# A change to a kernel

A Trainium2 kernel in raw Bass. Each change is traced through the code before it is run; then its result is given, and at the end why.

## The inputs

The reference program's inputs, by name, type and shape:

~~~text
x: float32 [16, 128, 256]
ctx_1024: float32 [16, 128, 256]
L0_attn_Q_w: float32 [16, 256, 64]
L0_attn_Q_b: float32 [16, 64]
L0_attn_K_w: float32 [16, 256, 64]
L0_attn_K_b: float32 [16, 64]
L0_attn_V_w: float32 [16, 256, 64]
L0_attn_V_b: float32 [16, 64]
L0_attn_O_w: float32 [16, 64, 256]
L0_attn_O_b: float32 [256]
L0_xattn_Wq: float32 [256, 1024]
L0_xattn_Wkv: float32 [256, 2048]
L0_xattn_Wout: float32 [1024, 256]
L0_xattn_bout: float32 [256]
L0_ffn_gate_w: float32 [8, 256]
L0_ffn_up_w: float32 [8, 256, 256]
L0_ffn_up_b: float32 [8, 256]
L0_ffn_down_w: float32 [8, 256, 256]
L0_ffn_down_b: float32 [8, 256]
L0_ffn_sh_up_w: float32 [256, 256]
L0_ffn_sh_up_b: float32 [256]
L0_ffn_sh_down_w: float32 [256, 256]
L0_ffn_sh_down_b: float32 [256]
~~~

## The kernel

This version passes the check below. Parts that the changes do not touch are left out, as marked.

~~~python
from contextlib import ExitStack
import itertools
import concourse.bass as bass
from concourse import mybir
F32 = mybir.dt.float32
F32R = mybir.dt.float32r
U32 = mybir.dt.uint32
I32 = mybir.dt.int32
BF16 = mybir.dt.bfloat16
ALU = mybir.AluOpType
ACT = mybir.ActivationFunctionType
AX = mybir.AxisListType
P = 128
SEQS, S, D = 16, 128, 256
HEADS, DH = 16, 64
TOK = SEQS * S
KT = D // P
GROUP = 512
G = TOK // GROUP
GT = GROUP // P
QUADS = HEADS // 4
UNITS = QUADS * G
SLOTS = 2 * UNITS
SPG = 2 * QUADS
QW = 4 * DH
NX = 9
NE = 8
SCALE = DH ** -0.5
NEG = -1.0e30
EPS = 1e-5
ROOT_GUESS = float(0x5f3759df)
NEWTON = 3
WARM_UP = 12
INNER = HEADS * DH
IT = INNER // P
Q, K, V, O = range(4)
PARTS = (slice(Q, V), slice(V, O), slice(O, O + 1))
EARLY = 17
TILES = 2 * TOK // P + NE - 1
LATER = TILES - EARLY
XW = D + 2
ID, SECOND = D, D + 1
REGION = TOK + P
XG_ROWS = NE * REGION + P
Y_ROWS = 2 * TOK + TILES * P
UNUSED = 1.0e6
ROUND = 12582912.0
XR, YR = 4, 8
ALONE = 16
MIDDLE = (((G - 1) * 2 * GROUP - EARLY * P) + NE * (P - 1)) // P
PAD_AFTER = 9
STAGED = ((8, 0), (8, 1), (0, 0), (0, 1), (1, 0), (2, 0), (2, 1), (3, 0), (4, 0), (4, 1), (1, 1), (5, 0), (6, 0), (6, 1),
          (3, 1), (7, 0), (5, 1), (7, 1))
BOUT = NX
def slices(i, n):
    return slice(i * n, (i + 1) * n)
def decoder_program(nc, x, x_t, ctx_t_in, w_quads, w_cross, w_experts, w_gate, col_bias, row_bias, down_bias,
                    out):
    st = ExitStack()
    with st:
        def sb(name, shape, dt=F32):
            return st.enter_context(nc.sbuf_tensor(name, shape, dt))
        def sem(name):
            return st.enter_context(nc.semaphore(name))
# ... lines 65 to 68 left out
        w_hi = sb("w_hi", [P, NX, 2, KT * D], F32R)
        w_lo = sb("w_lo", [P, NX, 2, KT * D], F32R)
        qkv = sb("qkv", [P, 12 * GROUP])
        probs = sb("probs", [P, 2, 2, GROUP])
        probs_t = sb("probs_t", [P, 2, GROUP])
        ot_hi = sb("ot_hi", [P, 2, GROUP], F32R)
        ot_lo = sb("ot_lo", [P, 2, GROUP], F32R)
        rows = sb("rows", [P, NX + 1, D], F32R)
        sel = sb("sel", [P, 2, P], F32R)
        ex_raw = sb("ex_raw", [P, 2, KT * D])
        wvo = sb("wvo", [P, KT, D])
# ... lines 80 to 134 left out
        def quad_part(w, quad, part):
            return w[:, 2 * quad + part // 2, part % 2, :].rearrange("p (k n) -> p k n", k=KT)
        staged = w_raw[:, :, :, :].rearrange("p b a n -> p (b a n)")
        ctx_t = staged[:, 0:2 * GROUP].rearrange("p (k n) -> p k n", k=KT)
        x2_t = staged[:, 4 * GROUP:6 * GROUP].rearrange("p (k n) -> p k n", k=KT)
        rows_raw = staged[:, 0:(NX + 1) * D]
        late = staged[:, 6 * GROUP:8 * GROUP]
        n = TOK // P
# ... lines 143 to 167 left out
        xg_dram = nc.dram_tensor("xg_dram", (XG_ROWS, XW), F32).ap()
        y_dram = nc.dram_tensor("y_dram", (Y_ROWS, D), F32).ap()
        up_rows = nc.dram_tensor("up_rows", (2 * NX, P), F32).ap()
        bank = [st.enter_context(nc.psum_tensor(f"bank{i}", [P, GROUP], F32)) for i in range(8)]
# ... lines 172 to 178 left out
        route_bank = [bank[7]] * (G - 1) + [bank[6]]
        sup_bank = [bank[0:2], bank[2:4], bank[0:2], bank[6:8]]
        sdn_bank = [bank[4:6], bank[6:8], bank[2:4], bank[6:8]]
        t_up, t_down = bank[0:2], bank[2:4]
        def turn_slot(i):
            return (i < ALONE or i % 2 == 0)
        def last_in_turn_slot(i):
            return i - 1 if i < ALONE else i - 2 if i > ALONE + 1 else {ALONE: ALONE - 1, ALONE + 1: None}[i]
        t_x = [bank[4 if turn_slot(i) else 6][:, 0:D] for i in range(TILES)]
        t_h = [bank[5 if turn_slot(i) else 7][:, 0:D] for i in range(TILES)]
        in_xt = [sem(f"in_xt{b}") for b in range(G)]
        in_x = [sem(f"in_x{b}") for b in range(G)]
        in_xt0 = [sem(f"in_xt0_k{k}") for k in range(KT)]
        in_quad = [sem(f"in_quad_{n}") for n in "qkvo"]
        q_split, k_split, v_split = sem("q_split"), sem("k_split"), sem("v_split")
        table_ready = sem("table_ready")
        in_cols, in_bcast, in_cross = sem("in_cols"), sem("in_bcast"), sem("in_cross")
        in_raw = [[sem(f"in_raw_{n}{b}") for b in range(2)] for n in ("qk", "v", "o")]
        in_ex = [sem("in_ex0"), sem("in_ex1")]
        in_ctx = sem("in_ctx")
        consts_ready, blank_ready, tables_ready = sem("consts_ready"), sem("blank_ready"), sem("tables_ready")
        pool_step, pool_half = sem("pool_step"), sem("pool_half")
        xt_hi_ready, xt_ready, x_ready = sem("xt_hi_ready"), sem("xt_ready"), sem("x_ready")
        in_gate = sem("in_gate")
        wvo_step, wvo_ready = sem("wvo_step"), sem("wvo_ready")
        w_split = [sem("w_split_qk"), sem("w_split_v"), sem("w_split_o")]
        ex_split = sem("ex_split")
        proj_qk, proj_v, proj_o = sem("proj_qk"), sem("proj_v"), sem("proj_o")
        qk_ready, v_ready, o_added = sem("qk_ready"), sem("v_ready"), sem("o_added")
        scores, masked, exped = sem("scores"), sem("masked"), sem("exped")
        rsum_ready, probs_ready = sem("rsum_ready"), sem("probs_ready")
        transposed, pt_a, pt_b = sem("transposed"), sem("pt_a"), sem("pt_b")
        pv_done, ot_hi_ready, ot_ready = sem("pv_done"), sem("ot_hi_ready"), sem("ot_ready")
        dve_step = sem("dve_step")
        padded, pads_ready, cols_turned, cols_taken = (sem("padded"), sem("pads_ready"), sem("cols_turned"),
                                                       sem("cols_taken"))
        rows_zeroed, in_up_rows, in_rows, rows_ready = (sem("rows_zeroed"), sem("in_up_rows"), sem("in_rows"),
                                                        sem("rows_ready"))
        sel_col_ready, sel_ready = sem("sel_col_ready"), sem("sel_ready")
        cross_done, cross_added = sem("cross_done"), sem("cross_added")
        shift2_ready, x2_half = sem("shift2_ready"), sem("x2_half")
        x2_ready, x2_tp, x2_t_ready, x2_split = sem("x2_ready"), sem("x2_tp"), sem("x2_t_ready"), sem("x2_split")
        x2_hi_ready, x2_split_last = sem("x2_hi_ready"), sem("x2_split_last")
        logit_done, logits_taken = sem("logit_done"), sem("logits_taken")
        chosen_ready, rank_done, place_ready = sem("chosen_ready"), sem("rank_done"), sem("place_ready")
        id_ready, lists_ready, count_taken = sem("id_ready"), sem("lists_ready"), sem("count_taken")
        sent = [sem(f"sent{g}") for g in range(G)]
        up_done, silu_done, hid_hi_done, hid_ready = sem("up_done"), sem("silu_done"), sem("hid_hi_done"), sem("hid_ready")
        down_done, shared_added = sem("down_done"), sem("shared_added")
        in_xg = [sem(f"in_xg{b}") for b in range(XR)]
        xg_turned, xg_hi_ready, xg_ready = sem("xg_turned"), sem("xg_hi_ready"), sem("xg_ready")
        t_up_done, th_ready, th_turned = sem("t_up_done"), sem("th_ready"), sem("th_turned")
        hd_hi_ready, hd_ready = sem("hd_hi_ready"), sem("hd_ready")
        t_down_done, yt_ready = sem("t_down_done"), sem("yt_ready")
        y_sent = [sem(f"y_sent{b}") for b in range(YR)]
        in_y = [[sem(f"in_y{g}_{c}") for c in range(2)] for g in range(G)]
        shift_ready, exp_ready, x3_ready = sem("shift_ready"), sem("exp_ready"), sem("x3_ready")
        norm3_ready, norm3_last, x3_half = sem("norm3_ready"), sem("norm3_last"), sem("x3_half")
        guess_ready, root_step = sem("guess_ready"), sem("root_step")
        out_done = sem("out_done")
        block = st.enter_context(nc.Block())
        def v_bias(s):
            return cols[:, 2 * IT + 2 * s.qo + s.pp:2 * IT + 2 * s.qo + s.pp + 1]
        def three(pe, o, a_hi, a_lo, b_hi, b_lo, first, last):
            pe.matmul(o, a_hi, b_hi, start=first, stop=False)
            pe.matmul(o, a_hi, b_lo, start=False, stop=False)
            return pe.matmul(o, a_lo, b_hi, start=False, stop=last)
        class Slot:
            def __init__(s, p):
                s.p = p
                s.par = s.pp = p % 2
                s.unit = p // 2
                s.ub = s.unit % 2
# ... lines 252 to 260 left out
            def n(s, per_slot, c):
                return s.p * per_slot + c
            def u(s, per_unit, c):
                return s.unit * per_unit + c
        def all_slots(emit, behind):
            for p in range(SLOTS + 2):
                emit(Slot(p))
                for then in behind.get(p, ()):
                    then()
        def after(g, r):
            return SPG * g + SPG + 1 + r
        @block.sync
        def _(sp):
            def load_part(quad, i):
                part = PARTS[i]
                b = quad % 2
                sp.dma_start(w_raw[:, b, part, :].rearrange("p a (k n) -> p a k n", k=KT),
                             w_quads[quad, :, part, :, :]).then_inc(in_raw[i][b], 16)
            def load_xt(b):
                src = x_t[:, slices(b, GROUP)].rearrange("(k p) n -> p k n", p=P)
                sp.dma_start(xt_raw[b], src).then_inc(in_xt[b], 16)
            def load_x(b):
                sp.wait_ge(xt_ready, b + 1)
                sp.dma_start(xacc[:, slices(b, GT), 0:D], x[slices(b, GROUP), :].rearrange("(t p) d -> p t d", p=P)
                             ).then_inc(in_x[b], 16)
            def load_first(part):
                sp.dma_start(w_raw[:, 0, part, :].rearrange("p (k n) -> p k n", k=KT), w_quads[0, :, part, :, :]
                             ).then_inc(in_quad[part], 16)
            def load_cross(b):
                if b > 0:
                    sp.wait_ge(wvo_step, b)
                sp.dma_start(ex_raw[:, :, :], w_cross[b]).then_inc(in_cross, 16)
            def load_expert(i):
                e, half = STAGED[i]
                if i == 0:
                    sp.wait_ge(wvo_step, G)
                elif i >= 2:
                    sp.wait_ge(ex_split, i - 1)
                sp.dma_start(ex_raw[:, i % 2, :], w_experts[half, e, :, :]).then_inc(in_ex[i % 2], 16)
# ... lines 300 to 330 left out
            for a in range(2):
                up, low = 32 * a, 64 + 32 * a
                sp.dma_start(rows_raw[up:up + 1, 0:NX * D], up_rows.rearrange("(o c) p -> o (c p)", o=1)
                             ).then_inc(in_rows, 16)
                sp.dma_start(rows_raw[up:up + 1, NX * D:(NX + 1) * D], row_bias[D:2 * D].unsqueeze(0)
                             ).then_inc(in_rows, 16)
                sp.dma_start(rows_raw[low:low + 1, 0:NX * D], down_bias.rearrange("(o e) d -> o (e d)", o=1)
                             ).then_inc(in_rows, 16)
            sp.wait_ge(blank_ready, 1)
# ... lines 340 to 364 left out
            def load_y(g):
                src = y_dram[slices(g, 2 * GROUP), :].rearrange("(t p c) d -> c p t d", p=P, c=2)
                for c in range(2):
                    sp.dma_start(yg[g][c], src[c]).then_inc(in_y[g][c], 16)
# ... lines 369 to 385 left out
        def _(pool):
            nc.gpsimd.memset(ident[:, :], 0.0).then_inc(pool_step, 1)
            nc.gpsimd.memset(mask[:, :], 0.0).then_inc(pool_step, 1)
            pool.wait_ge(pool_step, 2)
            nc.gpsimd.affine_select(out=ident[:, :], in_=ident[:, :], compare_op=ALU.not_equal, fill=1.0, base=0,
                                    pattern=[[-1, P]], channel_multiplier=1).then_inc(consts_ready, 1)
            nc.gpsimd.affine_select(out=mask[:, :], in_=mask[:, :], compare_op=ALU.is_ge, fill=NEG, base=0,
                                    pattern=[[-1, P]], channel_multiplier=1).then_inc(consts_ready, 1)
            nc.gpsimd.iota(iota8[:, :, :], pattern=[[0, GT], [1, NE]], base=0, channel_multiplier=0,
                           allow_small_or_imprecise_dtypes=True).then_inc(consts_ready, 1)
            halves = 0
            def split(hi, lo, raw, done):
                nonlocal halves
                halves += 1
                nc.gpsimd.tensor_copy(hi, raw).then_inc(pool_half, 1)
                pool.wait_ge(pool_half, halves)
                nc.gpsimd.tensor_tensor(lo, raw, hi.bitcast(F32), ALU.subtract).then_inc(done, 1)
            def split_part(quad, i):
                b = quad % 2
                pool.wait_ge(in_raw[i][b], 16 * (quad // 2 + 1 if i == 2 else (quad + 1) // 2))
                part = PARTS[i]
                n = part.stop - part.start
                blk, at = 2 * quad + part.start // 2, part.start % 2
                split(w_hi[:, blk, at:at + n, :], w_lo[:, blk, at:at + n, :], w_raw[:, b, part, :], w_split[i])
            def split_expert(i):
                e, half = STAGED[i]
                unit = UNITS - QUADS + e // 2 + 1
                if e < NE and e % 2 == 0:
                    pool.wait_ge(proj_qk, 4 * unit)
                elif e < NE:
                    pool.wait_ge((proj_v, proj_o)[half], 2 * unit)
                pool.wait_ge(in_ex[i % 2], 16 * (i // 2 + 1))
                split(w_hi[:, e, half, :], w_lo[:, e, half, :], ex_raw[:, i % 2, :], ex_split)
            def add_ob(b):
                tile = xacc[:, slices(b, GT), 0:D]
                if b == 0:
                    pool.wait_ge(in_bcast, 16)
                pool.wait_ge(in_x[b], 16)
                nc.gpsimd.tensor_tensor(tile, tile, bcast[:, 0:D].unsqueeze(1).to_broadcast([P, GT, D]), ALU.add
                                        ).then_inc(x_ready, 1)
            def tables():
                nc.gpsimd.memset(ones_b[:, :], 1.0)
                nc.gpsimd.memset(before_b[:, :], 1.0)
                nc.gpsimd.memset(upto[:, :, :], 1.0)
                nc.gpsimd.iota(base_f[:, :], pattern=[[REGION, NE]], base=0, channel_multiplier=0,
                               allow_small_or_imprecise_dtypes=True)
                nc.gpsimd.iota(pad_base[:, :], pattern=[[REGION, NE]], base=0, channel_multiplier=0,
                               allow_small_or_imprecise_dtypes=True)
                nc.gpsimd.iota(tile_no[:, 0:EARLY], pattern=[[1, EARLY]], base=0, channel_multiplier=0,
                               allow_small_or_imprecise_dtypes=True)
                nc.gpsimd.iota(tile_no[:, EARLY:TILES], pattern=[[1, LATER]], base=0, channel_multiplier=0,
                               allow_small_or_imprecise_dtypes=True)
                nc.gpsimd.iota(tile_row[:, 0:EARLY], pattern=[[P, EARLY]], base=0, channel_multiplier=0,
                               allow_small_or_imprecise_dtypes=True)
                nc.gpsimd.iota(tile_row[:, EARLY:TILES], pattern=[[P, LATER]], base=0, channel_multiplier=0,
                               allow_small_or_imprecise_dtypes=True)
                nc.gpsimd.iota(spare_row[:, :], pattern=[[P, TILES]], base=2 * TOK, channel_multiplier=1,
                               allow_small_or_imprecise_dtypes=True).then_inc(pool_step, 1)
                pool.wait_ge(pool_step, 3)
                nc.gpsimd.affine_select(out=before_b[:, :], in_=before_b[:, :], compare_op=ALU.is_ge, fill=0.0, base=-1,
                                        pattern=[[1, P]], channel_multiplier=-1)
                nc.gpsimd.affine_select(out=upto[:, :, :], in_=upto[:, :, :], compare_op=ALU.is_ge, fill=0.0, base=0,
                                        pattern=[[1, 2 * NE], [-1, 2 * NE]], channel_multiplier=0)
                nc.gpsimd.affine_select(out=base_f[:, :], in_=base_f[:, :], compare_op=ALU.is_ge, fill=0.0, base=0,
                                        pattern=[[0, NE]], channel_multiplier=-1).then_inc(pool_step, 1)
                pool.wait_ge(pool_step, 4)
                nc.gpsimd.tensor_copy(base_b[:, :], base_f[:, :]).then_inc(tables_ready, 1)
            def number_rows():
                nc.gpsimd.iota(xacc[:, :, ID:ID + 1], pattern=[[2 * P, TOK // P], [0, 1]], base=0, channel_multiplier=2,
                               allow_small_or_imprecise_dtypes=True).then_inc(id_ready, 1)
            def split_rows():
                pool.wait_ge(in_rows, 96)
                nc.gpsimd.tensor_copy(rows[:, :, :], rows_raw.rearrange("p (e n) -> p e n", n=D)).then_inc(pool_step, 1)
                pool.wait_ge(pool_step, 5)
                nc.gpsimd.tensor_tensor(rows_raw, rows_raw, rows[:, :, :].rearrange("p e n -> p (e n)").bitcast(F32),
                                        ALU.subtract).then_inc(pool_step, 1)
                pool.wait_ge(pool_step, 6)
                for r in (32, 96):
                    nc.gpsimd.tensor_copy(rows[r:r + 1, :, :], rows_raw[r:r + 1, :].rearrange("p (e n) -> p e n", n=D)
                                          ).then_inc(rows_ready, 1)
                pool.wait_ge(rows_ready, 2)
            def x2_lo(g):
                for k in range(KT):
                    pool.wait_ge(x2_hi_ready, 2 * g + k + 1)
                    pool.wait_ge(x2_t_ready, 2 * g + k + 1)
                    nc.gpsimd.tensor_tensor(xt_lo[:, k, slices(g, GROUP)], x2_t[:, k, :],
                                            xt_hi[:, k, slices(g, GROUP)].bitcast(F32), ALU.subtract
                                            ).then_inc(x2_split, 1)
            def send(g, c):
                if c == 0:
                    if g == 0:
                        pool.wait_ge(id_ready, 1)
                    pool.wait_ge(place_ready, g + 1)
                i, j = divmod(c, GT)
                pool.indirect_dma_start(xg_dram, bass.IndirectOffsetOnAxis(ap=place[:, g, i, j:j + 1], axis=0),
                                        xacc[:, g * GT + j, :], None).then_inc(sent[g], 16)
            def send_in_slot(g, r):
                p = after(g, 7) + r
                pool.wait_ge(transposed, 2 * p - 1)
                send(g, 2 * r)
                pool.wait_ge(pv_done, p)
                send(g, 2 * r + 1)
            def send_y(i):
                pool.wait_ge(yt_ready, i + 1)
                pool.indirect_dma_start(y_dram, bass.IndirectOffsetOnAxis(ap=target[:, i:i + 1], axis=0),
                                        yt[:, i % YR, :], None).then_inc(y_sent[i % YR], 16)
            roots = 0
            def root(g):
                nonlocal roots
                def step(ins):
                    nonlocal roots
                    roots += 1
                    ins.then_inc(root_step, 1)
                    pool.wait_ge(root_step, roots)
                v, r, q = var_eps[:, g, :], rstd[:, g, :], root_sq[:, g, :]
                pool.wait_ge(guess_ready, g + 1)
                for _ in range(NEWTON):
                    step(nc.gpsimd.tensor_tensor(q, r, r, ALU.mult))
# ... lines 504 to 521 left out
            split_part(3, 2)
            nc.gpsimd.memset(rows_raw, 0.0).then_inc(rows_zeroed, 1)
            tables()
            add_ob(1)
# ... lines 526 to 546 left out
            send(2, 0)
            pool.wait_ge(pv_done, SLOTS - 1)
            send(2, 1)
            split_expert(16)
            send(2, 2)
            pool.wait_ge(pv_done, SLOTS)
            send(2, 3)
            split_expert(17)
            send(2, 4)
            for c in range(5, 2 * GT):
                pool.wait_ge(up_done, 2 * (c - 4))
                send(2, c)
            send(G - 1, 0)
# ... lines 560 to 566 left out
        def _(pe):
            def project_qk(part, pair, g, quad, o):
                for k in range(KT):
                    mm = three(pe, o, quad_part(w_hi, quad, part)[:, k, slices(pair, P)],
                               quad_part(w_lo, quad, part)[:, k, slices(pair, P)],
                               xt_hi[:, k, slices(g, GROUP)], xt_lo[:, k, slices(g, GROUP)], k == 0, k == KT - 1)
                mm.then_inc(proj_qk, 1)
            def project_v(half, g, quad, o):
                for j in range(2):
                    tok = slices(g * GT + half * 2 + j, P)
                    for k in range(KT):
                        mm = three(pe, o[:, slices(j, QW)], xt_hi[:, k, tok], xt_lo[:, k, tok],
                                   quad_part(w_hi, quad, V)[:, k, :], quad_part(w_lo, quad, V)[:, k, :],
                                   k == 0, k == KT - 1)
                mm.then_inc(proj_v, 1)
            def project_o(half, quad, o):
                for j in range(2):
                    tok = slices(half * 2 + j, P)
                    for k in range(KT):
                        mm = three(pe, o[:, slices(j, D)], ot_hi[:, k, tok], ot_lo[:, k, tok],
                                   quad_part(w_hi, quad, O)[:, k, :], quad_part(w_lo, quad, O)[:, k, :],
                                   k == 0, k == KT - 1)
                mm.then_inc(proj_o, 1)
            pe.wait_ge(consts_ready, 3)
            for _ in range(WARM_UP):
                pe.matmul(bank[0][:, 0:P], ident[:, :], ident[:, :], start=True, stop=True)
            pe.wait_ge(in_cols, 16)
            pe.transpose(bank[1][0:2 * NX, 0:P], cols[:, 3 * IT:3 * IT + 2 * NX], ident[:, :]).then_inc(cols_turned, 1)
# ... lines 595 to 606 left out
            def cross_weights(r):
                pe.wait_ge(in_cross, 16 * (r + 1))
                for i in range(2):
                    for m in range(KT):
                        mm = pe.matmul(bank[7][:, slices(m, D)], ex_raw[:, 0, i * D + m * P:i * D + (m + 1) * P],
                                       ex_raw[:, 1, slices(i, D)], start=(r == 0 and i == 0 and m == 0),
                                       stop=(r == G - 1 and i == 1), skip_group_check=True)
                mm.then_inc(wvo_step, 1)
            def slot(s):
# ... lines 616 to 646 left out
                def score():
                    pe.wait_ge(qk_ready, s.u(4, 4))
                    if s.p > 0:
                        pe.wait_ge(masked, s.n(8, 0))
                    for j in range(GT):
                        for h in range(2):
                            rows_h = slices(h, DH)
                            mm = pe.matmul(sc_bank[h][:, slices(j, P)], qt[s.ub][rows_h, s.pp, slices(j, P)],
                                           kt[s.ub][rows_h, s.pp, slices(j, P)], start=True, stop=True)
                            if j == GT - 1:
                                mm.then_inc(scores, 1)
                def turn(h):
                    pe.wait_ge(probs_ready, s.n(2, h - 1))
                    if s.p >= 2:
                        pe.wait_ge((pt_a, pt_b)[h], s.n(1, -1))
                    for j in range(GT):
                        mm = pe.transpose(tr_bank[h][:, slices(j, P)], probs[:, 1 - s.par, h, slices(j, P)], ident[:, :])
                    mm.then_inc(transposed, 1)
# ... lines 665 to 677 left out
                if s.back:
# ... lines 679 to 684 left out
                    for j in range(GT):
                        for h in range(2):
                            c = (1 - s.pp) * P + h * DH
                            mm = pe.matmul(pv_bank[slices(h, DH), slices(j, P)], vb[:, j, c:c + DH],
                                           probs_t[:, h, slices(j, P)], start=True, stop=True)
                    mm.then_inc(pv_done, 1)
                fill(3)
            def cross(g, half):
# ... lines 693 to 706 left out
                for j in range(2):
                    o = cross_bank[g][half][:, slices(j, D)]
                    pe.matmul(o, sel[:, 0, :], rows[:, BOUT, :], start=True, stop=False)
                    for k in range(KT):
                        mm = pe.matmul(o, ctx_t[:, k, slices(2 * half + j, P)], wvo[:, k, :],
                                       start=False, stop=(k == KT - 1))
                mm.then_inc(cross_done, 1)
            def x2_turn(g, k):
                if k == 0:
                    pe.wait_ge(x2_ready, g + 1)
                    if g == G - 1:
                        pe.wait_ge(x2_half, 1)
                        pe.wait_ge(silu_done, 6)
                elif g < G - 1:
                    pe.wait_ge(x2_t_ready, 2 * g + 1)
                for j in range(GT):
                    mm = pe.transpose(turn_bank[g][k][:, slices(j, P)], xacc[:, g * GT + j, slices(k, P)], ident[:, :])
                mm.then_inc(x2_tp, 1)
            def route(g):
                pe.wait_ge(in_gate, 16)
                pe.wait_ge(x2_t_ready, 2 * g + 2)
                if g == G - 1:
                    pe.wait_ge(shared_added, 4)
                for j in range(GT):
                    for k in range(KT):
                        mm = pe.matmul(route_bank[g][:, slices(j, NE)], x2_t[:, k, slices(j, P)], gate[:, k, :],
                                       start=(k == 0), stop=(k == KT - 1))
                mm.then_inc(logit_done, 1)
            def rank(g):
# ... lines 736 to 742 left out
                pe.matmul(o.rearrange("p (j e) -> p j e", j=GT), ones_b[:, :],
                          base_b[:, :].unsqueeze(1).to_broadcast([P, GT, NE]), start=True, stop=False)
                for t in range(g * GT):
                    pe.matmul(o.rearrange("p (j e) -> p j e", j=GT), ones_b[:, :],
                              chosen[:, t:t + 1, :].to_broadcast([P, GT, NE]), start=False, stop=False)
                for j in range(GT - 1):
                    n = GT - 1 - j
                    pe.matmul(o[:, (j + 1) * NE:].rearrange("p (j e) -> p j e", j=n), ones_b[:, :],
                              here[:, j:j + 1, :].to_broadcast([P, n, NE]), start=False, stop=False)
                mm = pe.matmul(o.rearrange("p (j e) -> p j e", j=GT), before_b[:, :], here, start=False, stop=True)
                if g >= G - 2:
                    for t in range(g * GT + GT):
                        mm = pe.matmul(fr_bank[:, GT * NE:GT * NE + NE], ones_b[:, :], chosen[:, t, :],
                                       start=(t == 0), stop=(t == g * GT + GT - 1))
                mm.then_inc(rank_done, 1)
            def shared_up(g):
                if g < G - 1:
                    pe.wait_ge(x2_split, 2 * g + 2)
                else:
                    pe.wait_ge(x2_split_last, 2)
                if g == 0:
                    pe.wait_ge(masked, 8 * SLOTS)
                    pe.wait_ge(ex_split, 2)
                elif g == 1:
                    pe.wait_ge(pt_a, SLOTS)
                    pe.wait_ge(pt_b, SLOTS)
                elif g == 2:
                    pe.wait_ge(silu_done, 2)
                else:
                    pe.wait_ge(logits_taken, G)
                    pe.wait_ge(place_ready, G)
                    pe.wait_ge(count_taken, 2)
                for m in range(2):
                    for k in range(KT):
                        c = slice(k * D + m * P, k * D + (m + 1) * P)
                        mm = three(pe, sup_bank[g][m][:, :], w_hi[:, NE, 0, c], w_lo[:, NE, 0, c],
                                   xt_hi[:, k, slices(g, GROUP)], xt_lo[:, k, slices(g, GROUP)], k == 0, k == KT - 1)
                    mm.then_inc(up_done, 1)
            def shared_down(g):
                pe.wait_ge(hid_ready, 2 * g + 2)
                if g == 0:
                    pe.wait_ge(o_added, 2 * UNITS)
                elif g == 1:
                    pe.wait_ge(cross_added, 2 * G)
                elif g == 2:
                    pe.wait_ge(silu_done, 4)
                for half in range(2):
                    for j in (2 * half, 2 * half + 1):
                        o = sdn_bank[g][half][:, slices(j % 2, D)]
                        pe.matmul(o, sel[:, 1, :], rows[:, NE, :], start=True, stop=False)
                        for k in range(KT):
                            tok = slice(g * GROUP + j * P, g * GROUP + (j + 1) * P)
                            mm = three(pe, o, xt_hi[:, k, tok], xt_lo[:, k, tok], w_hi[:, NE, 1, slices(k, D)],
                                       w_lo[:, NE, 1, slices(k, D)], False, k == KT - 1)
                    mm.then_inc(down_done, 1)
            def of_expert(w, e, half):
                return w[:, bass.ds(e, 1), half, :].rearrange("p e n -> p (e n)")
            def tile_turn_x(i):
                pe.wait_ge(in_xg[i % XR], 16 * (i // XR + 1))
                prior = last_in_turn_slot(i)
                if i == 0:
                    pe.wait_ge(shared_added, 2)
                elif prior is None:
                    pe.wait_ge(shared_added, 2 * G)
                else:
                    pe.wait_ge(xg_ready, prior + 1)
                for k in range(KT):
                    mm = pe.transpose(t_x[i][:, slices(k, P)], xg[:, i % XR, slices(k, P)], ident[:, :])
                mm.then_inc(xg_turned, 1)
            def tile_up(i, e):
                pe.wait_ge(xg_ready, i + 1)
                if i >= 2:
                    pe.wait_ge(th_ready, i - 1)
                else:
                    pe.wait_ge(silu_done, 6)
                o = t_up[i % 2][:, 0:D]
                pe.matmul(o, sel[:, 0, :], rows[:, bass.ds(e, 1), :].rearrange("p e n -> p (e n)"),
                          start=True, stop=False)
                hi, lo = of_expert(w_hi, e, 0), of_expert(w_lo, e, 0)
                for k in range(KT):
                    mm = three(pe, o, xg_hi[:, i % 2, k, :], xg_lo[:, i % 2, k, :], hi[:, slices(k, D)],
                               lo[:, slices(k, D)], False, k == KT - 1)
                mm.then_inc(t_up_done, 1)
            def tile_turn_h(i):
                pe.wait_ge(th_ready, i + 1)
                prior = last_in_turn_slot(i)
                if i > 0 and prior is not None:
                    pe.wait_ge(hd_ready, prior + 1)
                for k in range(KT):
                    mm = pe.transpose(t_h[i][:, slices(k, P)], th[:, i % 2, slices(k, P)], ident[:, :])
                mm.then_inc(th_turned, 1)
            def tile_down(i, e):
# ... lines 835 to 839 left out
                o = t_down[i % 2][:, 0:D]
                pe.matmul(o, sel[:, 1, :], rows[:, bass.ds(e, 1), :].rearrange("p e n -> p (e n)"),
                          start=True, stop=False)
                hi, lo = of_expert(w_hi, e, 1), of_expert(w_lo, e, 1)
                for k in range(KT):
                    mm = three(pe, o, hd_hi[:, i % 2, k, :], hd_lo[:, i % 2, k, :], hi[:, slices(k, D)],
                               lo[:, slices(k, D)], False, k == KT - 1)
                mm.then_inc(t_down_done, 1)
            behind = {3 + r: [lambda r=r: cross_weights(r)] for r in range(G)}
# ... lines 849 to 888 left out
        def _(act):
# ... lines 890 to 893 left out
            def split_xt(b):
                act.wait_ge(in_xt[b], 16)
                nc.scalar.activation(xt_hi[:, :, slices(b, GROUP)], xt_raw[b], ACT.Copy).then_inc(xt_hi_ready, 1)
# ... lines 897 to 900 left out
            def take_qk(f, quad, ub):
                dst = (qt, kt)[f // 2][ub][:, f % 2, :]
                b = quad * 2 + (f // 2) * IT + f % 2
                nc.scalar.activation(dst, pj_bank[f % 2][:, :], ACT.Identity, bias=cols[:, b:b + 1]).then_inc(qk_ready, 1)
            def take_wvo():
                act.wait_ge(wvo_step, G)
                nc.scalar.activation(wvo[:, :, :], bank[7][:, :].rearrange("p (k n) -> p k n", k=KT), ACT.Copy
                                     ).then_inc(wvo_ready, 1)
            def take_v(f, ub):
                nc.scalar.activation(vv[ub][:, 2 * f:2 * f + 2, :],
                                     pj_bank[f][:, :].rearrange("p (j n) -> p j n", j=2), ACT.Copy).then_inc(v_ready, 1)
# ... lines 912 to 924 left out
                def take(f):
                    if s.pp == 0 and s.proj:
                        act.wait_ge(proj_qk, s.u(4, 4 + f + 1))
                        take_qk(f, s.qn, 1 - s.ub)
                    if s.pp == 1 and f < 2 and s.proj:
                        act.wait_ge(proj_v, s.u(2, 2 + f + 1))
                        take_v(f, 1 - s.ub)
                def exps(h):
                    for j in range(GT):
                        act.wait_ge(masked, s.n(8, 4 * h + j + 1))
                        tile = probs[:, s.par, h, slices(j, P)]
                        nc.scalar.activation(tile, tile, ACT.Exp, scale=-1.0, bias=negmax[:, s.par, h, j:j + 1],
                                             accum_out=sums[:, s.par, h, j:j + 1]).then_inc(exped, 1)
                def take_pt_b():
                    act.wait_ge(transposed, s.n(2, 0))
                    nc.scalar.activation(probs_t[:, 1, :], tr_bank[1][:, :], ACT.Copy).then_inc(pt_b, 1)
# ... lines 941 to 966 left out
            def load_ctx(g):
                if g == 0:
                    act.wait_ge(rows_ready, 2)
                src = ctx_t_in[:, slices(g, GROUP)].rearrange("(k p) n -> p k n", p=P)
                act.dma_start(ctx_t, src).then_inc(in_ctx, 16)
            def make_sel():
                act.wait_ge(sel_col_ready, 1)
                for half in range(2):
                    last = nc.scalar.activation(sel[:, half, :], ident[:, :], ACT.Identity, scale=0.0,
                                                bias=sel_col[:, half:half + 1])
                last.then_inc(sel_ready, 1)
            def next_ctx(g):
                act.wait_ge(cross_done, 2 * g + 2)
                load_ctx(g + 1)
            def norm2_half():
                act.wait_ge(shift2_ready, 1)
                for j in range(GT // 2, GT):
                    tile = xacc[:, (G - 1) * GT + j, 0:D]
                    last = nc.scalar.activation(tile, tile, ACT.Identity, scale=rstd[:, 1, j:j + 1],
                                                bias=nmr[:, G - 1, j:j + 1])
                last.then_inc(x2_half, 1)
            def take_x2(g, k):
                act.wait_ge(x2_tp, 2 * g + k + 1)
                if k == 0 and g > 0:
                    act.wait_ge(x2_split, 2 * g)
                nc.scalar.activation(xt_hi[:, k, slices(g, GROUP)], turn_bank[g][k][:, :], ACT.Copy
                                     ).then_inc(x2_hi_ready, 1)
                nc.scalar.activation(x2_t[:, k, :], turn_bank[g][k][:, :], ACT.Copy).then_inc(x2_t_ready, 1)
            def shared_hidden(g):
                for m in range(2):
                    act.wait_ge(up_done, 2 * g + m + 1)
                    b = 3 * IT + 2 * NE + m
                    nc.scalar.activation(hid[g][:, m, :], sup_bank[g][m][:, :], ACT.Silu, bias=cols[:, b:b + 1]
                                         ).then_inc(silu_done, 1)
                for m in range(2):
                    act.wait_ge(silu_done, 2 * g + m + 1)
                    nc.scalar.activation(xt_hi[:, m, slices(g, GROUP)], hid[g][:, m, :], ACT.Copy
                                         ).then_inc(hid_hi_done, 1)
            def tile_x_hi(i):
                act.wait_ge(xg_turned, i + 1)
                if i >= 2:
                    act.wait_ge(t_up_done, i - 1)
                nc.scalar.activation(xg_hi[:, i % 2, :, :], t_x[i].rearrange("p (k n) -> p k n", k=KT),
                                     ACT.Copy).then_inc(xg_hi_ready, 1)
            def tile_silu(i):
                act.wait_ge(t_up_done, i + 1)
                if i >= 2:
                    act.wait_ge(th_turned, i - 1)
                nc.scalar.activation(th[:, i % 2, :], t_up[i % 2][:, 0:D], ACT.Silu).then_inc(th_ready, 1)
            def tile_h_hi(i):
                act.wait_ge(th_turned, i + 1)
                if i >= 2:
                    act.wait_ge(t_down_done, i - 1)
                nc.scalar.activation(hd_hi[:, i % 2, :, :], t_h[i].rearrange("p (k n) -> p k n", k=KT),
                                     ACT.Copy).then_inc(hd_hi_ready, 1)
            def tile_y(i):
                act.wait_ge(t_down_done, i + 1)
                if i >= YR:
                    act.wait_ge(y_sent[i % YR], 16 * (i // YR))
                nc.scalar.activation(yt[:, i % YR, :], t_down[i % 2][:, 0:D], ACT.Copy).then_inc(yt_ready, 1)
            def weights_exp(t):
                act.wait_ge(shift_ready, 1 if t.start == 0 else 2)
                nc.scalar.activation(expd[:, t, :], shifted[:, t, :], ACT.Exp).then_inc(exp_ready, 1)
            def finish(g, tiles):
                if g < G - 1:
                    act.wait_ge(norm3_ready, g + 1)
                else:
                    act.wait_ge(norm3_last, 1)
                for j in range(tiles):
                    tile = xacc[:, g * GT + j, 0:D]
                    last = nc.scalar.activation(tile, tile, ACT.Identity, scale=rstd[:, g, j:j + 1],
                                                bias=nmr[:, g, j:j + 1])
                last.then_inc(x3_ready, 1)
# ... lines 1040 to 1072 left out
        def _(dve):
            nc.vector.memset(warm[:, :], 0.0).then_inc(table_ready, 1)
            steps = 0
            def step(ins):
                nonlocal steps
                steps += 1
                ins.then_inc(dve_step, 1)
                dve.wait_ge(dve_step, steps)
            def xt_low(b, k, count):
                dve.wait_ge(xt_hi_ready, count)
                hi = xt_hi[:, k, slices(b, GROUP)]
                return nc.vector.tensor_tensor(xt_lo[:, k, slices(b, GROUP)], xt_raw[b][:, k, :], hi.bitcast(F32),
                                               ALU.subtract)
            def split_xt(b):
                xt_low(b, slice(0, KT), KT + b).then_inc(xt_ready, 1)
            def split_part(part, done):
                dve.wait_ge(in_quad[part], 16)
                raw = w_raw[:, 0, part, :].rearrange("p (k n) -> p k n", k=KT)
                step(nc.vector.tensor_copy(quad_part(w_hi, 0, part), raw))
                nc.vector.tensor_tensor(quad_part(w_lo, 0, part), raw, quad_part(w_hi, 0, part).bitcast(F32),
                                        ALU.subtract).then_inc(done, 1)
            split_part(Q, q_split)
# ... lines 1095 to 1100 left out
            def slot(s, inside, small):
                parts = small.get(s.p, lambda: iter(()))()
                def mask_and_max(h):
                    dve.wait_ge(scores, s.n(2, h + 1))
                    for j in range(GT):
                        nc.vector.tensor_tensor_reduce(
                            probs[:, s.par, h, slices(j, P)], sc_bank[h][:, slices(j, P)], mask[:, :], -SCALE, 3.0e38,
                            ALU.add, ALU.min, negmax[:, s.par, h, j:j + 1]).then_inc(masked, 1)
                        drip(parts, 1)
                def normalise(h):
                    dve.wait_ge(exped, s.n(8, 4 * h + 4))
                    nc.vector.reciprocal(rsum[:, h, :], sums[:, s.par, h, :]).then_inc(rsum_ready, 1)
                    dve.wait_ge(rsum_ready, s.n(2, h + 1))
                    tile = probs[:, s.par, h, :].rearrange("p (j k) -> p j k", j=GT)
                    nc.vector.tensor_tensor(tile, tile, rsum[:, h, :].unsqueeze(2).to_broadcast([P, GT, P]), ALU.mult
                                            ).then_inc(probs_ready, 1)
                def add_o(half):
                    dve.wait_ge(proj_o, s.u(2, half - 1))
                    if half == 0 and s.qo == 0:
                        dve.wait_ge(x_ready, s.go + 1)
                    o = s.o_bank[half]
                    tile = xacc[:, s.go * GT + 2 * half:s.go * GT + 2 * half + 2, 0:D]
                    nc.vector.tensor_tensor(tile, o[:, :].rearrange("p (j n) -> p j n", j=2), tile,
                                            ALU.add).then_inc(o_added, 1)
# ... lines 1125 to 1147 left out
            def issue(ins):
                nonlocal steps
                steps += 1
                ins.then_inc(dve_step, 1)
                return steps
            def drip(parts, n):
                for _ in range(n):
                    next(parts, None)
            def flush(parts):
                for _ in parts:
                    pass
            def moments(which, g):
                for j in range(GT):
                    last = nc.vector.bn_stats(stats[:, which, j, :], xacc[:, g * GT + j, 0:D])
                step(last)
                for j in range(GT):
                    last = nc.vector.bn_aggr(mv[:, which, j, :], stats[:, which, j, :])
                step(last)
# ... lines 1166 to 1185 left out
            def apply(g, which, tiles=range(GT)):
                for j in tiles:
                    tile = xacc[:, g * GT + j, 0:D]
                    last = nc.vector.tensor_scalar(tile, tile, mv[:, which, j, 0:1], rstd[:, which, j:j + 1],
                                                   ALU.subtract, ALU.mult)
                return last
            def stats1(g):
                dve.wait_ge(o_added, 2 * QUADS * (g + 1))
                moments(0, g)
            def add_cross(g, half):
                dve.wait_ge(cross_done, 2 * g + half + 1)
                for j in range(2):
                    tile = xacc[:, g * GT + 2 * half + j, 0:D]
                    last = nc.vector.scalar_tensor_tensor(out=tile, in0=tile,
                                                          scalar=rstd[:, 0, 2 * half + j:2 * half + j + 1],
                                                          in1=cross_bank[g][half][:, slices(j, D)], op0=ALU.mult,
                                                          op1=ALU.add)
                last.then_inc(cross_added, 1)
            def stats2(g):
                dve.wait_ge(cross_added, 2 * g + 2)
                moments(1, g)
            def norm2(g):
                apply(g, 1).then_inc(x2_ready, 1)
            def norm2_half():
                nc.vector.scalar_tensor_tensor(out=nmr[:, G - 1, :], in0=mv[:, 1, :, 0], scalar=-1.0, in1=rstd[:, 1, :],
                                               op0=ALU.mult, op1=ALU.mult).then_inc(shift2_ready, 1)
                apply(G - 1, 1, range(GT // 2)).then_inc(x2_ready, 1)
            def best_two(g):
# ... lines 1214 to 1234 left out
                for i in range(2):
                    last = nc.vector.tensor_tensor(hot[:, i, :, :], iota8[:, :, :],
                                                   idx2[:, :, i:i + 1].to_broadcast([P, GT, NE]), ALU.is_equal)
                at = issue(last)
                yield
# ... lines 1240 to 1242 left out
            def places(g):
                dve.wait_ge(rank_done, g + 1)
                ranks = fr_bank[:, 0:GT * NE].rearrange("p (j e) -> p j e", j=GT)
                for i in range(2):
                    last = nc.vector.tensor_tensor(ranked[:, i, :, :], hot[:, i, :, :], ranks, ALU.mult)
                at = issue(last)
                yield
                dve.wait_ge(dve_step, at)
                at = issue(nc.vector.tensor_reduce(place_f[:, :, :], ranked[:, :, :, :], AX.X, ALU.add))
                yield
                dve.wait_ge(dve_step, at)
                nc.vector.tensor_copy(place[:, g, :, :], place_f[:, :, :]).then_inc(place_ready, 1)
            def tiles_in(counts, offset, result):
                n, s = count[:, 0, :], count[:, 1, :]
                at = issue(nc.vector.tensor_scalar(n, counts, offset, 1.0 / P, ALU.add, ALU.mult))
                yield
                dve.wait_ge(dve_step, at)
                at = issue(nc.vector.tensor_scalar(s, n, ROUND, None, ALU.add))
                yield
                dve.wait_ge(dve_step, at)
                at = issue(nc.vector.tensor_scalar(result, s, -ROUND, None, ALU.add))
                yield
                dve.wait_ge(dve_step, at)
            def list_tiles(moved):
                n, here = EARLY, slice(0, EARLY)
                at = issue(nc.vector.tensor_tensor(mark[:, :, :],
                                                   tile_no[:, here].unsqueeze(2).to_broadcast([P, n, NE]),
                                                   ends[:, 0:NE].unsqueeze(1).to_broadcast([P, n, NE]), ALU.is_ge))
                yield
                dve.wait_ge(dve_step, at)
                nc.vector.tensor_reduce(tile_e[:, here], mark[:, :, :], AX.X, ALU.add)
                at = issue(nc.vector.tensor_tensor(marked[:, :, :], mark[:, :, :],
                                                   moved.unsqueeze(1).to_broadcast([P, n, NE]), ALU.mult))
                yield
                dve.wait_ge(dve_step, at)
# ... lines 1278 to 1283 left out
            def list_counts():
                counts = fr_bank[:, GT * NE:GT * NE + NE]
                f = need[:, :]
                dve.wait_ge(rank_done, G - 1)
                nc.vector.memset(start[:, 2 * NE:2 * NE + 1], 0.0)
                yield from tiles_in(counts, -(P / 2 - 0.5), f)
                yield from tiles_in(counts, P / 2 - 0.5, top[:, 0:NE])
                nc.vector.tensor_scalar(count[:, 3, :], f, -1.0, None, ALU.mult).then_inc(count_taken, 1)
            def list_early():
                f, a = need[:, :], whole[:, :]
                dve.wait_ge(count_taken, 1)
                at = issue(nc.vector.tensor_tensor(summed, upto[:, 0:NE, 0:NE],
                                                   f.unsqueeze(1).to_broadcast([P, NE, NE]), ALU.mult))
                yield
                dve.wait_ge(dve_step, at)
# ... lines 1299 to 1318 left out
            def list_later():
# ... lines 1320 to 1327 left out
                at = issue(nc.vector.tensor_tensor(summed2, upto[:, :, :],
                                                   runs[:, :].unsqueeze(1).to_broadcast([P, wide, wide]), ALU.mult))
                yield
                dve.wait_ge(dve_step, at)
# ... lines 1332 to 1367 left out
            def hidden_lo(g):
                for m in range(2):
                    dve.wait_ge(hid_hi_done, 2 * g + m + 1)
                    nc.vector.tensor_tensor(xt_lo[:, m, slices(g, GROUP)], hid[g][:, m, :],
                                            xt_hi[:, m, slices(g, GROUP)].bitcast(F32), ALU.subtract
                                            ).then_inc(hid_ready, 1)
            def x2_lo(g):
                for k in range(KT):
                    dve.wait_ge(x2_t_ready, 2 * g + k + 1)
                    nc.vector.tensor_tensor(xt_lo[:, k, slices(g, GROUP)], x2_t[:, k, :],
                                            xt_hi[:, k, slices(g, GROUP)].bitcast(F32), ALU.subtract
                                            ).then_inc(x2_split_last, 1)
            def add_shared(g):
                dve.wait_ge(sent[g], 16 * 2 * GT)
                for half in range(2):
                    dve.wait_ge(down_done, 2 * g + half + 1)
                    tile = xacc[:, g * GT + 2 * half:g * GT + 2 * half + 2, 0:D]
                    nc.vector.tensor_tensor(tile, sdn_bank[g][half][:, :].rearrange("p (j n) -> p j n", j=2), tile,
                                            ALU.add).then_inc(shared_added, 1)
            def tile_x_lo(i):
                dve.wait_ge(in_xg[i % XR], 16 * (i // XR + 1))
                step(nc.vector.scalar_tensor_tensor(out=target_f[:, i:i + 1], in0=xg[:, i % XR, SECOND:SECOND + 1],
                                                    scalar=tile_e[:, i:i + 1], in1=xg[:, i % XR, ID:ID + 1],
                                                    op0=ALU.is_equal, op1=ALU.add))
                nc.vector.tensor_tensor(target[:, i:i + 1], target_f[:, i:i + 1], spare_row[:, i:i + 1], ALU.min)
                dve.wait_ge(xg_hi_ready, i + 1)
                nc.vector.tensor_tensor(xg_lo[:, i % 2, :, :], t_x[i].rearrange("p (k n) -> p k n", k=KT),
                                        xg_hi[:, i % 2, :, :].bitcast(F32), ALU.subtract).then_inc(xg_ready, 1)
            def tile_h_lo(i):
                dve.wait_ge(hd_hi_ready, i + 1)
                nc.vector.tensor_tensor(hd_lo[:, i % 2, :, :], t_h[i].rearrange("p (k n) -> p k n", k=KT),
                                        hd_hi[:, i % 2, :, :].bitcast(F32), ALU.subtract).then_inc(hd_ready, 1)
            def shift_logits(t):
                top1 = top8[:, t, 0:1]
                n = t.stop - t.start
                nc.vector.tensor_tensor(shifted[:, t, 0:NE], logits[:, t, :], top1.to_broadcast([P, n, NE]), ALU.subtract)
                nc.vector.tensor_tensor(shifted[:, t, NE:NE + 2], top8[:, t, 0:2], top1.to_broadcast([P, n, 2]),
                                        ALU.subtract).then_inc(shift_ready, 1)
                yield
# ... lines 1407 to 1432 left out
            def select_rows():
                four = ident[:, :].rearrange("p (a n) -> p a n", n=32)
                nc.vector.tensor_tensor(sel_col[:, :].unsqueeze(2), four[:, 0:4:2, 0:1], four[:, 1:4:2, 0:1], ALU.add
                                        ).then_inc(sel_col_ready, 1)
# ... lines 1437 to 1457 left out
            def guess(g):
                v, r = var_eps[:, g, :], rstd[:, g, :]
                at = issue(nc.vector.tensor_scalar(v, mv[:, g, :, 1], EPS, None, ALU.add))
                yield
                dve.wait_ge(dve_step, at)
                nc.vector.tensor_scalar(r.bitcast(I32), v.bitcast(I32), -0.5, ROOT_GUESS, ALU.mult, ALU.add
                                        ).then_inc(guess_ready, 1)
                yield
            def shift_mean(g):
                nc.vector.scalar_tensor_tensor(out=nmr[:, g, :], in0=mv[:, g, :, 0], scalar=-1.0, in1=rstd[:, g, :],
                                               op0=ALU.mult, op1=ALU.mult).then_inc(norm3_last, 1)
# ... lines 1469 to 1542 left out
def kernel(**inputs):
# ... lines 1544 to 1547 left out
    def heads_in(w):
        return w.reshape(QUADS, 4, KT, P, DH).transpose(0, 3, 2, 1, 4).reshape(QUADS, P, KT, QW)
# ... lines 1550 to 1556 left out
    def by_partition(w):
        return w.reshape(NX, KT, P, D).transpose(0, 2, 1, 3).reshape(NX, P, KT * D)
# ... lines 1559 to 1575 left out
    aps = {k: nc.dram_tensor(f"in_{k}", v.shape, F32, kind="ExternalInput").ap() for k, v in arrays.items()}
    out = nc.dram_tensor("out_0", (TOK, D), F32, kind="ExternalOutput").ap()
# ... lines 1578 to 1581 left out
~~~

## The check

Each version is built for the chip and then run in the instruction-level simulator with its race detector on. The run must end, and the outputs must be finite and agree with the reference within bounds. A version can fail by a data race, a semaphore race, a deadlock, NaN or inf, wrong values, a read of memory that it has not written, or a refusal by the build. The simulator fills memory that was never written with NaN and refuses most reads of bytes that still belong to an earlier tile.

## Change 1, to the kernel above

~~~diff
--- before.py
+++ after.py
@@ -212,6 +212,7 @@
         dve_step = sem("dve_step")
         padded, pads_ready, cols_turned, cols_taken = (sem("padded"), sem("pads_ready"), sem("cols_turned"),
                                                        sem("cols_taken"))
+        bias_moved = sem("bias_moved")
         rows_zeroed, in_up_rows, in_rows, rows_ready = (sem("rows_zeroed"), sem("in_up_rows"), sem("in_rows"),
                                                         sem("rows_ready"))
         sel_col_ready, sel_ready = sem("sel_col_ready"), sem("sel_ready")
@@ -455,6 +456,12 @@
                                allow_small_or_imprecise_dtypes=True).then_inc(id_ready, 1)
             def split_rows():
                 pool.wait_ge(in_rows, 96)
+                pool.wait_ge(x_ready, 2)
+                low = rows_raw[2 * P // 4:P, :].rearrange("p (e n) -> p e n", n=D)
+                nc.gpsimd.tensor_tensor(low[:, 0:NE, :], low[:, 0:NE, :],
+                                        low[:, NE:NE + 1, :].to_broadcast([P // 2, NE, D]), ALU.add
+                                        ).then_inc(bias_moved, 1)
+                pool.wait_ge(bias_moved, 1)
                 nc.gpsimd.tensor_copy(rows[:, :, :], rows_raw.rearrange("p (e n) -> p e n", n=D)).then_inc(pool_step, 1)
                 pool.wait_ge(pool_step, 5)
                 nc.gpsimd.tensor_tensor(rows_raw, rows_raw, rows[:, :, :].rearrange("p e n -> p (e n)").bitcast(F32),
@@ -789,11 +796,10 @@
                 for half in range(2):
                     for j in (2 * half, 2 * half + 1):
                         o = sdn_bank[g][half][:, slices(j % 2, D)]
-                        pe.matmul(o, sel[:, 1, :], rows[:, NE, :], start=True, stop=False)
                         for k in range(KT):
                             tok = slice(g * GROUP + j * P, g * GROUP + (j + 1) * P)
                             mm = three(pe, o, xt_hi[:, k, tok], xt_lo[:, k, tok], w_hi[:, NE, 1, slices(k, D)],
-                                       w_lo[:, NE, 1, slices(k, D)], False, k == KT - 1)
+                                       w_lo[:, NE, 1, slices(k, D)], k == 0, k == KT - 1)
                     mm.then_inc(down_done, 1)
             def of_expert(w, e, half):
                 return w[:, bass.ds(e, 1), half, :].rearrange("p e n -> p (e n)")
~~~

### Trace

1. The diff, hunk by hunk.
 - A new semaphore `bias_moved`.
 - `split_rows` on GpSimd gains `wait_ge(x_ready, 2)`, an in-place add over `rows_raw[64:128]` that adds block 8 to blocks 0..7, an increment of `bias_moved` and a wait for it.
 - `shared_down` on TensorE loses the matmul of `sel[:, 1, :]` by `rows[:, NE, :]`. The start flag moves to `k == 0` of `three`. Banks are `sdn_bank[g][half]`.

2. Semaphore space. Counting the printed `sem(...)` calls gives about 140 names, and one more is about 141. The chip has 256 per NeuronCore, of which some are reserved.

3. Could `wait_ge(x_ready, 2)` hang? `x_ready` is incremented by `add_ob(b)` on this same Pool queue. The printed order is `split_part(3, 2)`, the memset of `rows_raw`, `tables()`, `add_ob(1)`. `split_rows` waits for `pool_step` 5, while `tables` waits for 3 and 4, so it follows `tables` and then `add_ob(1)`, which is adjacent. The call of `add_ob(0)` is left out; its only inputs are `in_bcast` and `in_x[0]`. All printed increments come from one engine in order, so no second source can satisfy the wait. No cycle appears in the printed lines.

4. Are the added reads written first? `rows_raw` is `staged[:, 0:2560]`. The memset increments `rows_zeroed`. The loads are three per pass, two passes, 16 each: 96, matching `in_rows` 96. For a=0 and a=1, `low` is 64 and 96, taking blocks 0..8 from `down_bias`. Partitions 65..95 and 97..127 hold the memset zeros, as does block 9 on the low rows. The wait joining `rows_zeroed` to these loads is in left-out lines. The old `tensor_copy` reads the same whole region after the same 96, so the added reads reach no new bytes.

5. Operands and neighbours of the add. `low` is [64, 10, 256]; the output is [64, 8, 256], in1 is [64, 1, 256] broadcast to [64, 8, 256]. Output blocks 0..7 and input block 8 are disjoint. Everything is SBUF and starts at partition 64, which GpSimd may use. The following copy reads these bytes, and the Trainium skill's GPSIMD page says consecutive Pool instructions are no barrier between cores; `pool.wait_ge(bias_moved, 1)` orders them. ScalarE's `load_ctx(0)` reuses the region only after `rows_ready` 2, which is later still.

6. Does the hi/low split still hold? The hi copy and the subtraction run after the add, so row 64 holds hi and row 96 holds lo of (expert bias + shared bias). `sel_col[:, 1]` is `ident` columns 64 and 96, so `sel[:, 1, :]` sums both. `tile_down(i, e)` therefore adds b_e + b_shared to every routed row. Block 9 on partition 0/32, used by `cross`, is untouched.

7. PSUM in `shared_down`. For half=0, j=0 writes columns 0..255, k=0 with start true, six matmuls, stop at the last; then j=1 does columns 256..511. The second start clears the bank's bits, but the first group is complete, so its data stays. The removed matmul carried no wait of its own. The same holds for half=1 and for g=3. Bank data is finite and complete.

8. Is the sum the same? Before, a token got shared + b_shared + w0·(y0 + b0) + w1·(y1 + b1). After, it gets shared + w0·(y0 + b0 + b_shared) + w1·(y1 + b1 + b_shared). These agree only if w0 + w1 = 1. The weighting body, `weigh`, is left out. The printed input is telling: `shift_logits` stores `shifted[:, t, 0:NE]` for all eight logits and `shifted[:, t, NE:NE + 2]` for the top two, and `weights_exp` takes exp of all ten columns. Two renormalised weights would need only the last two columns; eight exponentials serve a denominator over all experts. Then w0 + w1 is below 1: for equal logits it is 2/8, leaving 0.75·b_shared missing. The error differs along D and between tokens, so the next normalisation does not remove it.

9. Weighing. The riskiest new access, the in-place add before the copy, is closed by the `bias_moved` wait. Orders, shapes and PSUM groups appear sound. The remaining fault is arithmetic: the shared bias is scaled by the routing weights, and the printed exponentials point to a softmax over eight experts. The forecast is finite but wrong values, with doubt from the unseen `weigh` and the size of the bias.

Verdict before the run: it gives wrong values (chance of passing: 14 in 100).

### Result

The version passed the check. It also gave the right result on a Trainium2 chip.

## Why change 1 passed

A near version failed with a data race:

~~~text
RaceCondition: Serialization hazard (Pool instruction with Q7 core 4 reading SBUF partitions 64-79 then Pool instruction with Q7 core 0 reading SBUF partitions 64-79): the earlier instruction is Pool instruction #50 and engine Pool is only synchronized with Pool instructions through #48 when the current instruction issues; two Q7 cores both reading, or both writing, the same 16 SBUF partitions at the same time can corrupt data and hang the Pool engine (seen on trn2 hardware). Make the Pool engine wait for the earlier instruction's completion before it issues the current one.
Earlier instruction:
[cut]
~~~

From that version to this one:

~~~diff
--- before.py
+++ after.py
@@ -457,4 +457,5 @@
             def split_rows():
                 pool.wait_ge(in_rows, 96)
+                pool.wait_ge(x_ready, 2)
                 low = rows_raw[2 * P // 4:P, :].rearrange("p (e n) -> p e n", n=D)
                 nc.gpsimd.tensor_tensor(low[:, 0:NE, :], low[:, 0:NE, :],
~~~

The place most easily broken is the new add over `rows_raw[2 * P // 4:P, :]`. Its operands start at partition 64, so Q7 core 0 serves partitions 64-79; for a Pool operand starting at partition 0, core 4 serves them. The preceding printed Pool work is `add_ob(1)`, an add over all 128 partitions of `xacc`, counted in `x_ready`.

`pool.wait_ge(x_ready, 2)` holds the new add until `add_ob(1)` is complete. The near version differs only by lacking that line. Its message reports core 4 reading 64-79 in Pool instruction #50, then core 0 reading 64-79, with Pool synchronized only through #48. #50 is likely `add_ob(1)`: the message as printed does not name it, but waiting for its count removed the report.

The rule, from the message: two cores reading, or both writing, the same 16 partitions at the same time can corrupt data and hang the engine, so Pool must wait for the earlier instruction. The tensors need not be the same. After the add, `pool.wait_ge(bias_moved, 1)` gives the same protection against the following copy from partition 0.

The passing runs also show the relocated bias within bounds on these inputs.

The trace in hindsight. Step 8 produced the wrong verdict. From "takes exp of all ten columns" it assumed a denominator over all eight experts, hence w0 + w1 below 1. The printed exponentials do not show how the weights are formed, so a missing 0.75·b_shared was never established. The result refutes the forecast error on these inputs; it does not by itself prove that the weights sum to one.

Step 5 named the neighbour after the add but not the one before it, and treated start partition 64 only as legal. Step 3 quoted `pool.wait_ge(x_ready, 2)` and called `add_ob(1)` adjacent, yet asked only whether the wait could hang. The printed `tile = xacc[:, slices(b, GT), 0:D]` starts at partition 0 and `low` at 64, which shows the differing core maps. Step 9 therefore credited `bias_moved` alone.

Step 2's count holds: the printed calls, with G = 4, make 140 semaphores, 141 with `bias_moved`.

To carry over. When a Pool compute instruction is added with operands starting at a partition other than 0, check that Pool waits for completion of differently based Pool instructions both before and after it, even when they touch unrelated tensors on the same partitions.
